# Splitting the completion semaphore of the adjacency stores, and moving the degree matmuls among the first weight transposes

A Trainium2 kernel in raw Bass, reviewed for correctness before it was run.

## The reference

~~~python
import numpy as np
import jax
import jax.numpy as jnp
def _softmax(x, axis=-1):
    return jax.nn.softmax(x, axis=axis)
def _gelu(x):
    return jax.nn.gelu(x, approximate=True)
def _silu(x):
    return jax.nn.silu(x)
def _sigmoid(x):
    return jax.nn.sigmoid(x)
def _layernorm(x, axis=-1, eps=1e-05):
    m = jnp.mean(x, axis=axis, keepdims=True)
    v = jnp.var(x, axis=axis, keepdims=True)
    return (x - m) / jnp.sqrt(v + eps)
def _scatter_add(tgt, idx, src, axis=0):
    return tgt.at[idx].add(src)
def _segment_sum(src, seg, n):
    return jax.ops.segment_sum(src, seg, n)
kernel_name = 'mk_gps_d1_gnn_r8_0c7856'
def setup_inputs(seed: int=0):
    np.random.seed(seed)
    _w = jnp.asarray
    def _rec_inputs():
        import jax
        import jax.numpy as jnp
        _gk = jax.random.key(seed)
        x = -0.0003019 + 1 * jax.random.normal(jax.random.fold_in(_gk, 1), (1250, 1024), jnp.float32)
        src = jax.random.randint(jax.random.fold_in(_gk, 2), (40000,), 0, 1250, jnp.int32)
        dst = jnp.minimum((1250 * jax.random.uniform(jax.random.fold_in(_gk, 3), (40000,)) ** 2.0).astype(jnp.int32), 9999)
        _o = jnp.argsort(dst, stable=True)
        src = src[_o]
        dst = dst[_o]
        return (x, src, dst)
    x, src, dst = _rec_inputs()
    def _L0_gnn_setup():
        import jax, jax.numpy as jnp
        import numpy as np
        N = 2500
        E = 40000
        D_IN = 1024
        D_OUT = 1024
        key = jax.random.key(seed)
        k1, k2, k3, k4 = jax.random.split(key, 4)
        x = jax.random.normal(k1, (N, D_IN), dtype=jnp.float32)
        edge_index = jax.random.randint(k2, (2, E), 0, N, dtype=jnp.int64)
        W = jax.random.normal(k3, (D_OUT, D_IN), dtype=jnp.float32) * (1.0 / np.sqrt(D_IN))
        b = jax.random.normal(k4, (D_OUT,), dtype=jnp.float32) * 0.01
        return {'x': x, 'edge_index': edge_index, 'W': W, 'b': b}
    _L0_gnn_all = _L0_gnn_setup()
    _L0_gnn_in = {k: v for k, v in _L0_gnn_all.items() if k in ('W', 'b')}
    del _L0_gnn_all
    def _L0_mix_setup():
        import jax, jax.numpy as jnp
        import numpy as np
        B, N, C, H = (4, 1024, 1024, 16)
        D = C // H
        key = jax.random.key(seed)
        k1, k2, k3 = jax.random.split(key, 3)
        scale_in = 1.0 / np.sqrt(C)
        return {'x': jax.random.normal(k1, (B, N, C), dtype=jnp.float32), 'w_qkv': jax.random.normal(k2, (C, 3 * C), dtype=jnp.float32) * scale_in, 'b_qkv': jnp.zeros((3 * C,), dtype=jnp.float32), 'w_proj': jax.random.normal(k3, (C, C), dtype=jnp.float32) * scale_in, 'b_proj': jnp.zeros((C,), dtype=jnp.float32)}
    _L0_mix_all = _L0_mix_setup()
    _L0_mix_in = {k: v for k, v in _L0_mix_all.items() if k in ('w_qkv', 'b_qkv', 'w_proj', 'b_proj')}
    del _L0_mix_all
    def _L0_ffn_setup():
        import jax, jax.numpy as jnp
        import numpy as np
        BLOCK = 32
        W_BITS = 4
        ACT_BITS = 16
        def act_qdq(x):
            qmax = 2.0 ** (ACT_BITS - 1) - 1.0
            scale = jnp.maximum(jnp.max(jnp.abs(x)) / qmax, 1e-12)
            return jnp.clip(jnp.round(x / scale), -qmax - 1.0, qmax) * scale
        def fixed_qdq_u16(x):
            scale = 1.0 / 65536.0
            return jnp.clip(jnp.round(x / scale), 0.0, 65535.0) * scale
        def lpbq_dequant(w):
            O, I = w.shape
            qmax = 2.0 ** (W_BITS - 1) - 1.0
            wb = w.reshape(O, I // BLOCK, BLOCK)
            s = jnp.maximum(jnp.max(jnp.abs(wb), axis=-1, keepdims=True) / qmax, 1e-12)
            wq = jnp.clip(jnp.round(wb / s), -qmax - 1.0, qmax) * s
            return wq.reshape(O, I)
        key = jax.random.key(seed)
        k1, k2, k3, k4 = jax.random.split(key, 4)
        B, S, H, I = (2, 512, 1024, 384)
        x = jax.random.normal(k1, (B, S, H), jnp.float32)
        w_gate = jax.random.normal(k2, (I, H), jnp.float32) * 0.02
        w_up = jax.random.normal(k3, (I, H), jnp.float32) * 0.02
        w_down = jax.random.normal(k4, (H, I), jnp.float32) * 0.02
        return {'x': x, 'w_gate': w_gate, 'w_up': w_up, 'w_down': w_down}
    _L0_ffn_all = _L0_ffn_setup()
    _L0_ffn_in = {k: v for k, v in _L0_ffn_all.items() if k in ('w_gate', 'w_up', 'w_down')}
    del _L0_ffn_all
    return {'x': x, 'src': src, 'dst': dst, 'L0_gnn_W': _L0_gnn_in['W'], 'L0_gnn_b': _L0_gnn_in['b'], 'L0_mix_w_qkv': _L0_mix_in['w_qkv'], 'L0_mix_b_qkv': _L0_mix_in['b_qkv'], 'L0_mix_w_proj': _L0_mix_in['w_proj'], 'L0_mix_b_proj': _L0_mix_in['b_proj'], 'L0_ffn_w_gate': _L0_ffn_in['w_gate'], 'L0_ffn_w_up': _L0_ffn_in['w_up'], 'L0_ffn_w_down': _L0_ffn_in['w_down']}
def reference(x, src, dst, L0_gnn_W, L0_gnn_b, L0_mix_w_qkv, L0_mix_b_qkv, L0_mix_w_proj, L0_mix_b_proj, L0_ffn_w_gate, L0_ffn_w_up, L0_ffn_w_down):
    import jax
    import jax.numpy as jnp
    def _L0_gnn_ref(x, edge_index, W, b):
        import jax, jax.numpy as jnp
        import numpy as np
        N = 2500
        E = 40000
        D_IN = 1024
        D_OUT = 1024
        num_nodes = x.shape[0]
        self_idx = jnp.arange(num_nodes, dtype=edge_index.dtype)
        ei = jnp.concatenate([edge_index, jnp.stack([self_idx, self_idx], axis=0)], axis=1)
        row, col = (ei[0], ei[1])
        h = jnp.einsum('nd,od->no', x, W) + b
        deg = jnp.zeros((num_nodes,), dtype=h.dtype).at[row].add(1.0)
        deg_inv_sqrt = deg ** (-0.5)
        norm = deg_inv_sqrt[row] * deg_inv_sqrt[col]
        msg = norm[:, None] * h[col]
        out = jax.ops.segment_sum(msg, row, num_segments=num_nodes)
        return out
    def _L0_mix_ref(x, w_qkv, b_qkv, w_proj, b_proj):
        import jax, jax.numpy as jnp
        import numpy as np
        B, N, C, H = (4, 1024, 1024, 16)
        D = C // H
        Bx, Nx, Cx = x.shape
        qkv = x @ w_qkv + b_qkv
        qkv = qkv.reshape(Bx, Nx, 3, H, D)
        qkv = jnp.transpose(qkv, (2, 0, 3, 1, 4))
        q, k, v = (qkv[0], qkv[1], qkv[2])
        q = jax.nn.elu(q) + 1.0
        k = jax.nn.elu(k) + 1.0
        kv = jnp.einsum('bhnd,bhne->bhde', k, v)
        out = jnp.einsum('bhnd,bhde->bhne', q, kv)
        z = 1.0 / (jnp.einsum('bhnd,bhd->bhn', q, k.sum(axis=2)) + 1e-08)
        out = out * z[..., None]
        out = jnp.transpose(out, (0, 2, 1, 3)).reshape(Bx, Nx, Cx)
        out = out @ w_proj + b_proj
        return out
    def _L0_ffn_ref(x, w_gate, w_up, w_down):
        import jax, jax.numpy as jnp
        import numpy as np
        BLOCK = 32
        W_BITS = 4
        ACT_BITS = 16
        def act_qdq(x):
            qmax = 2.0 ** (ACT_BITS - 1) - 1.0
            scale = jnp.maximum(jnp.max(jnp.abs(x)) / qmax, 1e-12)
            return jnp.clip(jnp.round(x / scale), -qmax - 1.0, qmax) * scale
        def fixed_qdq_u16(x):
            scale = 1.0 / 65536.0
            return jnp.clip(jnp.round(x / scale), 0.0, 65535.0) * scale
        def lpbq_dequant(w):
            O, I = w.shape
            qmax = 2.0 ** (W_BITS - 1) - 1.0
            wb = w.reshape(O, I // BLOCK, BLOCK)
            s = jnp.maximum(jnp.max(jnp.abs(wb), axis=-1, keepdims=True) / qmax, 1e-12)
            wq = jnp.clip(jnp.round(wb / s), -qmax - 1.0, qmax) * s
            return wq.reshape(O, I)
        x = act_qdq(x)
        up = act_qdq(x @ lpbq_dequant(w_up).T)
        gate = act_qdq(x @ lpbq_dequant(w_gate).T)
        sig = fixed_qdq_u16(jax.nn.sigmoid(gate))
        gate = act_qdq(gate * sig)
        o = act_qdq(gate * up)
        return o @ lpbq_dequant(w_down).T
    edge_index = jnp.stack([src, dst])
    xn = _layernorm(x, axis=-1)
    x = x + _L0_gnn_ref(xn, edge_index, L0_gnn_W, L0_gnn_b) + _L0_mix_ref(xn[None], L0_mix_w_qkv, L0_mix_b_qkv, L0_mix_w_proj, L0_mix_b_proj)[0]
    x = x + _L0_ffn_ref(_layernorm(x, axis=-1)[None], L0_ffn_w_gate, L0_ffn_w_up, L0_ffn_w_down)[0]
    return x
_drawn_inputs = setup_inputs
def setup_inputs(seed=0):
    import zlib
    import numpy as np
    out = dict(_drawn_inputs(seed))
    spreads = {'L0_mix_b_qkv': (0.0, 0.1), 'L0_mix_b_proj': (0.0, 0.1)}
    factors = {'L0_gnn_b': 6.066}
    for name, (base, spread) in spreads.items():
        noise = np.random.default_rng([zlib.crc32(name.encode()), seed]).standard_normal(out[name].shape)
        drawn = base * np.exp(spread * noise) if base else spread * noise
        out[name] = jnp.asarray(drawn.astype(out[name].dtype))
    for name, factor in factors.items():
        out[name] = (out[name] * factor).astype(out[name].dtype)
    return out
~~~

## The kernel before

This version passed the check below.

Parts that the change does not touch are left out, as marked.

~~~python
from contextlib import ExitStack
import concourse.bass as bass
from concourse import mybir
F32 = mybir.dt.float32
F32R = mybir.dt.float32r
F16 = mybir.dt.float16
BF16 = mybir.dt.bfloat16
I32 = mybir.dt.int32
ALU = mybir.AluOpType
ACT = mybir.ActivationFunctionType
AX = mybir.AxisListType
ds = bass.ds
MAGIC = 1.5 * 2.0 ** 23
QMAX = 32767.0
WMAX = 7.0
FLOOR = 1e-12
def gps_layer(nc, x, src, dst, w_gnn, b_gnn, w_qkv, b_qkv, w_proj, b_proj, w_gate, w_up, w_down, out):
    N, D = x.shape
    P = 125
    T = N // P
    KD = D // 128
    E = src.shape[0]
    Q = 4
    G = E // (P * Q)
    HC = 512
    NH, HD = 16, 64
    HK = HC // 2
    NPAIR = NH // 2
    I = w_up.shape[0]
    KI = I // 128
    CW = 418
    CS = (N - CW) // 2
    NC = 3
    BLK = 32
    NB = D // BLK
    AW = [(0, 417), (417, 417), (834, 416)]
    assert T * P == N and G * Q * P == E and G <= 128 and CS * 2 + CW == N and CS % 2 == 0
    top = [(nc.sbuf_base + 31) // 32 * 32]
    def size(shape, dt):
        width = 2 if dt in (F16, BF16) else 4
        for n in shape[1:]:
            width *= n
# ... lines 43 to 46 left out
    def place(name, shape, dt, at=None):
        return nc.alloc_sbuf_tensor_at(name, shape, dt, offset=region(size(shape, dt)) if at is None else at)
    def pack(at, end, *tensors):
        made = []
# ... lines 51 to 55 left out
    RX = region(T * D * 4)
    R1 = region(T * D * 4)
    R2 = region(T * D * 4)
    RA = region(size([P, T, N], F32))
    RW = region(2 * KD * HC * 4)
    end = top[0]
    Q1 = R2 + 2 * KD * N * 4
    X = place("X", [P, T, D], F32, RX)
    xn = place("xn", [P, T, D], F32, R1)
    (Ei, Ef) = pack(R2, RA,
        ("Ei", [G, 2, Q * P], I32), ("Ef", [G, 2, Q * P], F32))
    Ac = place("Ac", [P, T, N], F32, RA)
    (S1H, D1H, iota16, eT, gp1, rev, ov, ovt, zrow, zerob) = pack(RW, end,
        ("S1H", [P, Q, N], BF16), ("D1H", [P, Q, 128], BF16),
        ("iota16", [P, N], F16), ("eT", [P, G, 2, Q], F32),
        ("gp1", [T, G], F32), ("rev", [T, G], F32), ("ov", [T, G], F32), ("ovt", [T, G], F32),
        ("zrow", [P, 418], BF16), ("zerob", [P, 128], BF16))
    (xTh, xTl, RK, L) = pack(R2, RW,
        ("xTh", [128, KD, N], F32R), ("xTl", [128, KD, N], F32R),
        ("RK", [128, 2, 2, HC], F32),
        ("L", [128, NPAIR // 2, 128], F32))
    (WAh, WAl) = pack(RW, end, ("WAh", [128, KD, HC], F32R), ("WAl", [128, KD, HC], F32R))
    (WBh, WBl, hst) = pack(R1, R2, ("WBh", [128, KD, HC], F32R), ("WBl", [128, KD, HC], F32R),
        ("hst", [P, 4, HC], F32))
    WS = [(WAh, WAl), (WBh, WBl)]
    (wr, bg, fr, FSh, FSl, Dacc) = pack(RX, R1,
        ("wr", [128, 2, D], F32),
        ("bg", [P, D], F32),
        ("fr", [128, 2, D], F32),
        ("FSh", [128, KD, 128], F32R), ("FSl", [128, KD, 128], F32R),
        ("Dacc", [P, N], F32))
    KV = place("KV", [P, T, HC], F32, RX)
    (tmp, bkv) = pack(R1 - (2 * D + 4 * HK) * 4, R1,
        ("tmp", [P, 4, HK], F32),
        ("bkv", [P, 2 * D], F32))
    (Q0h, Q0l) = pack(RX, R1, ("Q0h", [128, NPAIR // 2, N], F32R), ("Q0l", [128, NPAIR // 2, N], F32R))
    (Q1h, Q1l) = pack(R1, R2, ("Q1h", [128, NPAIR // 2, N], F32R), ("Q1l", [128, NPAIR // 2, N], F32R))
    QS = [(Q0h, Q0l), (Q1h, Q1l)]
    (Q0u, Q0v) = pack(RX, R1, ("Q0u", [128, NPAIR // 2, N], F32), ("Q0v", [128, NPAIR // 2, N], F32))
    (Q1u, Q1v) = pack(R1, R2, ("Q1u", [128, NPAIR // 2, N], F32), ("Q1v", [128, NPAIR // 2, N], F32))
    QF = [(Q0u, Q0v), (Q1u, Q1v)]
    (MBh, MBl, xs, bp) = pack(R2, RA, ("MBh", [128, NPAIR, HC], F32R), ("MBl", [128, NPAIR, HC], F32R),
        ("xs", [P, 3, HC], F32), ("bp", [P, HC], F32))
    MS = [(place("MAh", [128, NPAIR, HC], F32R, RW), place("MAl", [128, NPAIR, HC], F32R, RW + KD * HC * 4)), (MBh, MBl)]
    Ar = place("Ar", [P, T, N], F32R, RA)
    X1 = place("X1", [P, T, D], F32, R2)
    HS = [pack(r, r + T * D * 4, (f"hs{n}h", [P, T, HC], F32R), (f"hs{n}l", [P, T, HC], F32R)) for n, r in enumerate((RX, R1))]
    hr = place("hr", [P, 8, HC], F32, RW)
    x2 = place("x2", [P, 2, D], F32, end - 2 * D * 4)
    x2T = place("x2T", [128, KD, N], F32, RX)
    xqh = place("xqh", [128, KD, N], F32R, RA)
    xql = place("xql", [128, KD, N], F32R, R1)
    (Wuh, Wul) = pack(RW, end - 2 * D * 4, ("Wuh", [128, KD, I], F32R), ("Wul", [128, KD, I], F32R))
    (Wgh, Wgl, up) = pack(RX, R1, ("Wgh", [128, KD, I], F32R), ("Wgl", [128, KD, I], F32R), ("up", [128, KI, N], F32))
    (gate, sig) = pack(RW, end, ("gate", [128, KI, N], F32), ("sig", [128, KI, N], F32))
    (oh, ol) = pack(RA, RW, ("oh", [128, KI, N], F32R), ("ol", [128, KI, N], F32R))
    (Wdh, Wdl) = pack(R1, R2, ("Wdh", [128, KI, D], F32R), ("Wdl", [128, KI, D], F32R))
    ident = place("ident", [128, 128], F32)
    KVB = place("KVB", [128, NPAIR, 128], F32)
    mask = place("mask", [128, 128], F32)
    ones = place("ones", [128, 2], F32)
    b8 = place("b8", [KD, 128], F32, R2 + 16384)
    bq = place("bq", [128, KD], F32)
    ksum = place("ksum", [128, NPAIR], F32)
    U = place("U", [T, T], F32, R2 + 17408)
    tb = place("tb", [T, 2], F32)
    cmm = place("cmm", [G, 2], F32)
    tl = place("tl", [T, 8], F32)
    bnd = place("bnd", [1, 3 * T + 2], I32)
    small = place("small", [128, 170], F32)
    bst = place("bst", [P, 2, 6], F32)
    bag = place("bag", [P, 2], F32)
    wmx = place("wmx", [128, 2, 2, NB], F32)
    assert top[0] <= nc.sbuf_usable_end, (top[0], nc.sbuf_usable_end)
    A_d = nc.dram_tensor("A_d", [N, N], F32, kind="Internal").ap()
    h_d = nc.dram_tensor("h_d", [N, D], F32, kind="Internal").ap()
    y_d = nc.dram_tensor("y_d", [N, D], F32, kind="Internal").ap()
    W_d = nc.dram_tensor("W_d", [3, 2, 128, 3 * D], F32, kind="Internal").ap()
    s1 = small[0:P, 0:T]; negm = small[0:P, T:2 * T]; s2 = small[0:P, 2 * T:3 * T]
    rstd = small[0:P, 3 * T:4 * T]; nmr = small[0:P, 4 * T:5 * T]
    deg = small[0:P, 5 * T:6 * T]; dis = small[0:P, 6 * T:7 * T]
    mhalf = small[0:P, 7 * T:8 * T]
    var2 = small[0:P, 8 * T:9 * T]; rstd2 = small[0:P, 9 * T:10 * T]
    nmr2 = small[0:P, 10 * T:11 * T]; m2 = small[0:P, 11 * T:12 * T]
    amax = small[:, 120:140]
    gmax = small[:, 140:150]
    sc = small[:, 150:170]
    CONSTS = 18
    GJ = 8
    FJ = 9
    AFTER = dict(zip((0, 1, 3, 4, 5, 7, 8, 10, 11, 12, 14, 15, 16), range(4, GJ + FJ)))
    QUANT = dict(zip((0, 2, 4, 6, 7, 9, 10, 12, 13), range(GJ, GJ + FJ)))
    SPLIT0 = {9: 0, 13: 1, 17: 2, 18: 3}
    SCALED = (7, 9)
    NQ = 2 * NC * 4
    PIECE = [(0, CW), (CW, CS), (CW + CS, CS)]
    def weight_tile(n):
        if n < GJ:
            b, loads = n % 2, n // 2 + 1
        else:
            b = (2, 3, 0, 1)[(n - GJ) % 4]
            loads = (n - GJ) // 4 + 1 + (GJ // 2 if b < 2 else 0)
        return (wr, fr)[b // 2][:, b % 2, :], b, 16 * loads
    ctx = ExitStack()
    with ctx:
        bank = [ctx.enter_context(nc.psum_tensor(f"bank{i}", [128, 512], F32)) for i in range(8)]
        def sem(name):
            return ctx.enter_context(nc.semaphore(name))
        s_consts = sem("consts")
        s_ld_e = sem("ld_e")
        s_ld_x = sem("ld_x")
        s_ld_bq = sem("ld_bq")
        s_ef = sem("ef")
        s_cmm_ready = sem("cmm_ready")
        s_e_tr = sem("e_tr")
        s_eT_ready = sem("eT_ready")
        s_rng_mm = sem("rng_mm")
        s_rng_ready = sem("rng_ready")
        s_row_mm = sem("row_mm")
        s_bnd_ready = sem("bnd_ready")
        s_oh_ready = sem("oh_ready")
        s_oh_free = sem("oh_free")
        s_a_mm = sem("a_mm")
        s_a_ev = sem("a_ev")
        s_self_loops = sem("self_loops")
        s_d_acc = sem("d_acc")
        s_a_st = sem("a_st")
        s_deg_mm = sem("deg_mm")
        s_deg_cp = sem("deg_cp")
        s_dmax = sem("dmax")
        s_dmax_all = sem("dmax_all")
        s_flag = sem("flag")
        s_dis_ready = sem("dis_ready")
        s_sum1 = sem("sum1")
        s_mean1 = sem("mean1")
        s_sum2 = sem("sum2")
        s_rstd_ready = sem("rstd_ready")
        s_xn_ready = sem("xn_ready")
        s_tr_mm = sem("tr_mm")
        s_tr_hi = sem("tr_hi")
        s_tr_lo = sem("tr_lo")
        s_ld_j0 = sem("ld_j0")
        s_ld_j1 = sem("ld_j1")
        s_ld_j2 = sem("ld_j2")
        s_ld_j3 = sem("ld_j3")
        s_ld_bg = sem("ld_bg")
        s_wt_mm = sem("wt_mm")
        s_wt_hi = sem("wt_hi")
        s_wt_lo = sem("wt_lo")
        s_f_st = sem("f_st")
        s_h_mm = sem("h_mm")
        s_h_b = sem("h_b")
        s_hst0 = sem("hst0")
        s_hst1 = sem("hst1")
        s_hst2 = sem("hst2")
        s_hst3 = sem("hst3")
        s_fq = sem("fq")
        s_f_ready = sem("f_ready")
# ... lines 214 to 311 left out
        def _(sp):
# ... lines 313 to 317 left out
            sp.dma_start(X[:], x.rearrange("(t p) d -> p t d", p=P)).then_inc(s_ld_x, 16)
            def piece(n):
                c, kp = divmod(n, 4)
                if n >= 2 and n - 2 < 24:
                    sp.wait_ge(s_sp_lo, n - 1)
                elif n >= 2:
                    sp.wait_ge(s_m_mm, 2 * (n - 2 - 24 + 1))
                for half in range(2):
                    if c < 4:
                        w = wk[:, 2 * kp:2 * kp + 2, D * (1 + half) + HK * c:D * (1 + half) + HK * (c + 1)]
                    else:
                        c0 = HC * (c % 2) + HK * half
                        w = (wk if c < 6 else wp)[:, 2 * kp:2 * kp + 2, c0:c0 + HK]
                    sp.dma_start(RK[:, n % 2, :, HK * half:HK * (half + 1)], w).then_inc(s_ld_k[n % 2], 16)
            sp.wait_ge(s_xn_ready, T)
            sp.dma_start(bg[:], b_gnn.partition_broadcast(P)).then_inc(s_ld_bg, 16)
            down = w_down.rearrange("(p a) i -> p (a i)", p=128)
            for n in range(GJ + FJ):
                f = n - GJ
                to, b, _loads = weight_tile(n)
                if f < 0:
                    rows = w_gnn[128 * n:128 * (n + 1), :]
                elif f < 3:
                    rows = down[:, D * f:D * (f + 1)]
                else:
                    w, a = divmod(f - 3, KI)
                    rows = (w_gate, w_up)[w][128 * a:128 * (a + 1), :]
                if n == 2:
                    for t in range(T):
                        sp.wait_ge(s_self_loops, t + 1)
                        sp.dma_start(A_d[P * t:P * (t + 1), :], Ac[:, t, :]).then_inc(s_a_st, 16)
                if 2 <= n < GJ:
                    sp.wait_ge(s_wt_mm, 2 * (n - 1))
                elif f in (2, 3) or f >= 4:
                    sp.wait_ge(s_wt_mm, 2 * (n - 3))
                sp.dma_start(to, rows).then_inc(s_ld_j[b], 16)
                if f == 3:
                    sp.wait_ge(s_a_st, 16 * T)
                    piece(0)
                    piece(1)
                    sp.wait_ge(s_deg_mm, 1)
                    sp.dma_start(bkv[:], b_qkv[D:3 * D].partition_broadcast(P)).then_inc(s_ld_bk, 16)
                if f in (7, 8):
                    piece(f - 5)
            for n in range(4, 28):
                piece(n)
            xt = x.rearrange("(t p) d -> t p d", p=P)
            yt = y_d.rearrange("(t p) d -> t p d", p=P)
            ht = h_d.rearrange("(t p) d -> t p d", p=P)
            sp.wait_ge(s_q_mm, NQ)
            sp.dma_start(bp[:], b_proj[cols(0)].partition_broadcast(P)).then_inc(s_ld_bp, 16)
            for i in range(3):
                sp.dma_start(xs[:, i, :], xt[i][:, cols(0)]).then_inc(s_xs[i], 16)
            for n in range(28, 32):
                piece(n)
            def gnn_features(n):
                if n >= 8:
                    sp.wait_ge(s_hs_lo, n - 7)
                sp.dma_start(hr[:, n % 8, :], ht[n % T][:, cols(n // T)]).then_inc(s_hr[n % 8], 16)
            for i in range(3, 2 * T):
                if i == T:
                    sp.wait_ge(s_m_mm, 2 * NPAIR)
                    sp.dma_start(Ar[:].bitcast(F32), A_d.rearrange("(t p) n -> p t n", p=P)).then_inc(s_ld_a, 16)
                    sp.wait_ge(s_p_ev, T)
                    sp.dma_start(bp[:], b_proj[cols(1)].partition_broadcast(P)).then_inc(s_ld_bp, 16)
                if i == T + 4:
                    sp.wait_ge(s_p_mm, T)
                    for n in range(4):
# ... lines 386 to 416 left out
        def _(pool):
# ... lines 418 to 422 left out
            const(pool.memset(U[:], 1.0))
            const(pool.memset(ones[:], 1.0))
            const(pool.memset(small[:], 0.0))
            const(pool.memset(KVB[:], 0.0))
            const(pool.memset(zrow[:], 0.0))
            const(pool.memset(zerob[:], 0.0))
            const(pool.iota(iota16[:], pattern=[[1, N]], base=0, channel_multiplier=0, allow_small_or_imprecise_dtypes=True))
            const(pool.iota(gp1[:], pattern=[[1, G]], base=1, channel_multiplier=0, allow_small_or_imprecise_dtypes=True))
            const(pool.iota(rev[:], pattern=[[-1, G]], base=G, channel_multiplier=0, allow_small_or_imprecise_dtypes=True))
            const(pool.iota(tb[:, 0:1], pattern=[[0, 1]], base=0, channel_multiplier=P, allow_small_or_imprecise_dtypes=True))
            const(pool.iota(tb[:, 1:2], pattern=[[0, 1]], base=P - 1, channel_multiplier=P, allow_small_or_imprecise_dtypes=True))
            pool.wait_ge(s_consts, 13)
            const(pool.affine_select(out=ident[:], in_=ident[:], compare_op=ALU.not_equal, fill=1.0, base=0, pattern=[[-1, 128]], channel_multiplier=1))
# ... lines 436 to 449 left out
            pool.wait_ge(s_xn_ready, T)
            pool.memset(Dacc[:], 0.0).then_inc(s_d_acc, 1)
            with pool.Fori(0, T) as t:
                pool.wait_ge(s_a_ev, t + 3)
                own = Ac[:, ds(t, 1), ds(P * t, P)].rearrange("p a n -> p (a n)")
                pool.tensor_tensor(own, own, ident[0:P, 0:P], ALU.add).then_inc(s_self_loops, 1)
                pool.wait_ge(s_self_loops, t + 1)
                pool.wait_ge(s_d_acc, t + 1)
                pool.tensor_tensor(Dacc[:], Dacc[:], Ac[:, ds(t, 1), :].rearrange("p a n -> p (a n)"), ALU.add).then_inc(s_d_acc, 1)
            pool.wait_ge(s_deg_cp, 2)
            pool.tensor_tensor(dis, deg, mhalf, ALU.pow).then_inc(s_dis_ready, 1)
# ... lines 461 to 463 left out
            for i in range(2 * T):
# ... lines 465 to 467 left out
                if n >= GJ:
# ... lines 469 to 471 left out
                    for part, t in enumerate((FSh, FSl)):
                        if f < 3:
                            to = W_d[0, part][:, D * f:D * (f + 1)].rearrange("p (k n) -> p k n", n=128)
                        else:
                            w, a = divmod(f - 3, KI)
                            to = W_d[1 + w, part].rearrange("p (k n) -> p k n", n=I)[:, :, 128 * a:128 * (a + 1)]
# ... lines 478 to 667 left out
        def _(dve):
# ... lines 669 to 676 left out
            for i in range(2):
                dve.tensor_copy(eT[:, :, i, :], bank[6 + i][0:P, 0:Q * G].rearrange("p (q g) -> p g q", q=Q)).then_inc(s_eT_ready, 1)
            dve.tensor_copy(bq[:], bank[7][:, Q * G:Q * G + KD]).then_inc(s_deg_cp, 1)
            dve.wait_ge(s_rng_mm, 1)
            dve.tensor_scalar(ovt[:], bank[0][0:T, 0:G], tb[:, 1:2], None, ALU.is_le).then_inc(s_rng_ready, 1)
# ... lines 682 to 692 left out
            dve.tensor_scalar(tl[:, 3:4], tl[:, 2:3], float(G - 2), None, ALU.min).then_inc(s_rng_ready, 1)
            dve.wait_ge(s_rng_ready, 8)
            dve.tensor_scalar(tl[:, 4:5], tl[:, 3:4], 2.0, None, ALU.add).then_inc(s_rng_ready, 1)
            dve.wait_ge(s_rng_ready, 9)
            dve.tensor_tensor(tl[:, 5:6], tl[:, 1:2], tl[:, 4:5], ALU.max).then_inc(s_rng_ready, 1)
            dve.wait_ge(s_rng_ready, 10)
            dve.tensor_tensor(tl[:, 6:7], tl[:, 5:6], tl[:, 3:4], ALU.subtract).then_inc(s_rng_ready, 1)
            dve.wait_ge(s_row_mm, 1)
            dve.tensor_copy(ovt[0:1, 0:3 * T], bank[2][0:1, 0:3 * T]).then_inc(s_rng_ready, 1)
            dve.wait_ge(s_rng_ready, 12)
            dve.tensor_tensor(ov[0:1, 0:T], ovt[0:1, 0:T], ovt[0:1, T:2 * T], ALU.subtract).then_inc(s_rng_ready, 1)
            dve.tensor_copy(bnd[0:1, T:3 * T], ovt[0:1, T:3 * T]).then_inc(s_bnd_ready, 1)
            dve.wait_ge(s_rng_ready, 13)
            dve.tensor_scalar(bnd[0:1, 0:T], ov[0:1, 0:T], float(G), None, ALU.add).then_inc(s_bnd_ready, 1)
            dve.wait_ge(s_bnd_ready, 2)
            dve.sem_inc(s_oh_free, Q)
            dve.sem_inc(s_a_ev, 2)
            dve.sem_inc(s_kvt_a, 4)
            dve.sem_inc(s_kvt_d, 2)
            dve.wait_ge(s_eT_ready, 2)
            with dve.Fori(0, T) as t:
                first = dve.value_load(bnd[0:1, ds(t, 1)], min_val=0, max_val=2 * G)
                begin = dve.value_load(bnd[0:1, ds(t + T, 1)], min_val=0, max_val=G * T)
                last = dve.value_load(bnd[0:1, ds(t + 2 * T, 1)], min_val=2, max_val=G * T)
                with dve.Fori(begin, last) as step:
                    g = dve.snap(nc.s_assert_within(step + first - G, 0, G - 1, skip_runtime_bounds_check_because='the steps of a tile take groups from its first to its last'))
                    for q in range(Q):
                        dve.wait_ge(s_oh_free, step * Q + q + 1)
                        dve.tensor_scalar(D1H[:, q, 0:P], iota16[:, ds(t * P, P)], eT[:, ds(g, 1), 0, q], None, ALU.is_equal)
                        dve.tensor_scalar(S1H[:, q, :], iota16[:], eT[:, ds(g, 1), 1, q], None, ALU.is_equal).then_inc(s_oh_ready, 1)
            dve.wait_ge(s_a_st, 16 * T)
            n = 0
            for k in range(KD):
                for a in range(0, T, 4):
                    w = P * min(4, T - a)
                    dve.wait_ge(s_tr_hi, n + 1)
                    dve.tensor_tensor(xTl[:, k, P * a:P * a + w], bank[(6 + n) % 8][:, 0:w], f32(xTh[:, k, P * a:P * a + w]), ALU.subtract).then_inc(s_tr_lo, 1)
                    n += 1
            dve.wait_ge(s_deg_mm, 1)
            dve.tensor_copy(deg, bank[0][0:P, 0:T]).then_inc(s_deg_cp, 1)
            dve.wait_ge(s_deg_cp, 2)
            dve.tensor_reduce(gmax[0:P, 9:10], deg, AX.X, ALU.max).then_inc(s_dmax, 1)
            cq = [0]
            def link(i):
                cq[0] += 1
                i.then_inc(s_fq, 1)
                dve.wait_ge(s_fq, cq[0])
            def quantise_weight(n):
                w, b, loads = weight_tile(n)
                w3 = w.rearrange("p (b e) -> p b e", e=BLK)
                scales = wmx[:, n % 2, 0, :]
                inverse = wmx[:, n % 2, 1, :]
                dve.wait_ge(s_ld_j[b], loads)
                if n >= GJ + 2:
                    dve.wait_ge(s_f_ready, n - GJ - 1)
                link(dve.tensor_reduce(scales, w3, AX.X, ALU.max, apply_absolute_value=True))
                link(dve.tensor_scalar(scales, scales, 1.0 / WMAX, FLOOR, ALU.mult, ALU.max))
                link(dve.reciprocal(inverse, scales))
                link(dve.tensor_tensor(w3, w3, inverse.unsqueeze(2).to_broadcast([128, NB, BLK]), ALU.mult))
                link(dve.tensor_scalar(w, w, MAGIC, MAGIC, ALU.add, ALU.subtract))
                link(dve.tensor_scalar(w, w, WMAX, -WMAX - 1.0, ALU.min, ALU.max))
            def low(n):
                for u in (2 * n, 2 * n + 1):
# ... lines 756 to 758 left out
                    if n < GJ:
                        h, a = divmod(n, 4)
                        at = (slice(0, 128), slice(b, b + 4), slice(128 * a, 128 * (a + 1)))
                        dve.tensor_tensor(WS[1 - h][1][at], ps, f32(WS[1 - h][0][at]), ALU.subtract).then_inc(s_wt_lo, 1)
                    else:
                        if u % 2 == 0 and n > GJ:
                            dve.wait_ge(s_f_st, 32 * (n - GJ))
# ... lines 766 to 867 left out
            for i in range(2 * T):
# ... lines 869 to 875 left out
                if h == 1:
# ... lines 877 to 886 left out
                    if t >= 1:
                        dve.wait_ge(s_x2_ready, t)
                        dve.tensor_reduce(amax[0:P, t - 1:t], x2[0:P, (t - 1) % 2, :], AX.X, ALU.max, apply_absolute_value=True).then_inc(s_x2_max, 1)
            dve.wait_ge(s_x2_ready, T)
            dve.tensor_reduce(amax[0:P, T - 1:T], x2[0:P, (T - 1) % 2, :], AX.X, ALU.max, apply_absolute_value=True).then_inc(s_x2_max, 1)
            dve.wait_ge(s_x2_max, T)
            cc = [0]
# ... lines 894 to 924 left out
            def maximum(t, i):
                sweep(lambda c, at: dve.tensor_reduce(amax[:, c:c + 1], t[:, :, at], AX.XY, ALU.max, apply_absolute_value=True))
                dve.wait_ge(s_sweep, NC * passes[0])
                dve.tensor_reduce(amax[:, 10 + i:11 + i], amax[:, 0:NC], AX.X, ALU.max).then_inc(s_am2, 1)
                dve.wait_ge(s_am2, i + 1)
            for c, (a, w) in enumerate(PIECE):
                dve.wait_ge(s_u_ev, KI * (c + 1))
                dve.tensor_reduce(amax[:, c:c + 1], up[:, :, a:a + w], AX.XY, ALU.max, apply_absolute_value=True).then_inc(s_sweep, 1)
            passes[0] = 1
            dve.wait_ge(s_sweep, NC)
# ... lines 935 to 940 left out
            for c, (a, w) in enumerate(PIECE):
                dve.wait_ge(s_u_ev, KI * (NC + c + 1))
                dve.tensor_reduce(amax[:, c:c + 1], gate[:, :, a:a + w], AX.XY, ALU.max, apply_absolute_value=True).then_inc(s_sweep, 1)
            passes[0] += 1
            dve.wait_ge(s_sweep, NC * passes[0])
# ... lines 946 to 948 left out
            def to_integers(scale, n, finish):
                for c, (a, w) in enumerate(PIECE):
                    v = gate[:, :, a:a + w]
                    if c == 0:
                        dve.tensor_scalar(v, v, scale, MAGIC, ALU.mult, ALU.add).then_inc(s_gate_i, 1)
                        dve.wait_ge(s_gate_i, 4 * n + 1)
                    else:
                        dve.wait_ge(s_gate_r, 2 * n + c)
                    dve.tensor_scalar(v, v, MAGIC + QMAX, MAGIC, ALU.min, ALU.subtract).then_inc(s_gate_i, 1)
# ... lines 958 to 988 left out
            for t in range(T):
                for h in range(2):
                    n = 2 * t + h
                    at = X1[:, t, :].rearrange("r (p a) -> r a p", a=KD)[:, 4 * h:4 * h + 4, :]
                    dve.wait_ge(s_dn_mm, n + 1)
                    dve.scalar_tensor_tensor(out=at, in0=bank[n % 8][0:P, :].rearrange("r (a p) -> r a p", a=4), scalar=sc[0:P, 8:9], in1=at, op0=ALU.mult, op1=ALU.add).then_inc(s_dn_ev, 1)
        @block.tensor
        def _(pe):
# ... lines 997 to 1001 left out
            pe.wait_ge(s_ld_bq, 16)
            pe.transpose(bank[7][:, Q * G:Q * G + KD], b8[:], ident[0:KD, 0:KD]).then_inc(s_e_tr, 1)
            pe.wait_ge(s_cmm_ready, 2)
            for i in range(2):
                m = pe.matmul(bank[i][0:T, 0:G], cmm[:, i:i + 1].to_broadcast([G, T]), ident[0:G, 0:G], start=True, stop=True)
            m.then_inc(s_rng_mm, 1)
            pe.wait_ge(s_rng_ready, 11)
            pe.matmul(bank[2][0:1, 0:T], tl[:, 3:4], ident[0:T, 0:T], start=True, stop=True)
            pe.matmul(bank[2][0:1, T:2 * T], tl[:, 6:7], U[:], start=True, stop=True)
            pe.matmul(bank[2][0:1, 2 * T:3 * T], tl[:, 6:7], U[:], start=True, stop=False)
            pe.matmul(bank[2][0:1, 2 * T:3 * T], tl[:, 6:7], ident[0:T, 0:T], start=False, stop=True).then_inc(s_row_mm, 1)
            pe.wait_ge(s_bnd_ready, 2)
            with pe.Fori(0, T // 2) as tt:
                for par in range(2):
# ... lines 1016 to 1019 left out
                    for b, (a, w) in enumerate(AW):
                        pe.matmul(bank[3 * par + b][0:P, 0:w], zerob[:, 0:P], zrow[:, 0:w], start=True, stop=False, skip_group_check=True)
                    with pe.Fori(begin, last) as step:
                        for q in range(Q):
                            pe.wait_ge(s_oh_ready, step * Q + q + 1)
                            for b, (a, w) in enumerate(AW):
                                m = pe.matmul(bank[3 * par + b][0:P, 0:w], D1H[:, q, 0:P], S1H[:, q, a:a + w], start=False, stop=False, skip_group_check=True)
                            m.then_inc(s_oh_free, 1)
                    for b, (a, w) in enumerate(AW):
                        m = pe.matmul(bank[3 * par + b][0:P, 0:2], zerob[:, 0:P], zrow[:, 0:2], start=False, stop=True, skip_group_check=True)
                    m.then_inc(s_a_mm, 1)
            def product(to, terms, count, more=False, begun=False):
                last = -1 if more else len(terms) * count - 1
                n = 0
                for k in range(count):
                    for left, right in terms:
                        m = pe.matmul(to, left(k), right(k), start=(n == 0 and not begun), stop=(n == last))
                        n += 1
                return m
            pe.wait_ge(s_xn_ready, T)
            n = 0
            for k in range(KD):
                for a in range(0, T, 4):
                    if n in (2, 5):
                        pe.wait_ge(s_a_ev, T + 1 + n // 5)
                    if n >= 8:
                        pe.wait_ge(s_tr_lo, n - 7)
                    for t in range(a, min(a + 4, T)):
                        m = pe.transpose(bank[(6 + n) % 8][:, P * (t - a):P * (t - a + 1)], xn[:, t, 128 * k:128 * (k + 1)], ident[0:P, 0:P])
                    m.then_inc(s_tr_mm, 1)
                    n += 1
            pe.wait_ge(s_tr_lo, n)
            pe.wait_ge(s_d_acc, T + 1)
            for t in range(T):
                m = pe.matmul(bank[0][0:P, t:t + 1], Dacc[:, P * t:P * (t + 1)], ones[0:P, 0:1], start=True, stop=True)
            m.then_inc(s_deg_mm, 1)
            def transposed_weights(n):
                rows, b, loads = weight_tile(n)
                if n < GJ:
                    pe.wait_ge(s_ld_j[b], loads)
                else:
                    pe.wait_ge(s_f_ready, n - GJ + 1)
                for u in (2 * n, 2 * n + 1):
                    if u >= 4:
                        pe.wait_ge(s_wt_lo, u - 3)
                    for q in range(4):
                        b = 4 * (u % 2) + q
                        m = pe.transpose(bank[4 + u % 4][:, 128 * q:128 * (q + 1)], rows[:, 128 * b:128 * (b + 1)], ident[:])
                    m.then_inc(s_wt_mm, 1)
            for n in range(4):
                transposed_weights(n)
            pe.wait_ge(s_deg_cp, 2)
            for i in range(2 * T):
                h, t = divmod(i, T)
                if t == 0:
                    pe.wait_ge(s_wt_lo, 8 * (h + 1))
                if i >= 4:
                    pe.wait_ge(s_h_b, i - 3)
                Wh, Wl = WS[1 - h]
                product(bank[i % 4][0:P, :], (
                    (lambda k: xTh[:, k, P * t:P * (t + 1)], lambda k: Wh[:, k, :]),
                    (lambda k: xTh[:, k, P * t:P * (t + 1)], lambda k: Wl[:, k, :]),
                    (lambda k: xTl[:, k, P * t:P * (t + 1)], lambda k: Wh[:, k, :])), KD).then_inc(s_h_mm, 1)
                if i in AFTER:
                    transposed_weights(AFTER[i])
            pe.wait_ge(s_wt_lo, 2 * (GJ + FJ))
            def kv_tiles(j, tiles):
                Wh, Wl = WS[1 - j % 2]
                for t in tiles:
                    pe.wait_ge(s_sp_lo, j * 4 + 4)
                    pe.wait_ge(s_kv_free, j * T + t + 1)
                    product(bank[t % 5][0:P, :], (
                        (lambda k: xTh[:, k, P * t:P * (t + 1)], lambda k: Wh[:, k, :]),
                        (lambda k: xTh[:, k, P * t:P * (t + 1)], lambda k: Wl[:, k, :]),
                        (lambda k: xTl[:, k, P * t:P * (t + 1)], lambda k: Wh[:, k, :])), KD).then_inc(s_kv_mm, 1)
            def kv_products(j):
                pe.wait_ge(s_kv_ready, (j + 1) * T + 2)
                pe.wait_ge(s_kvt_a, j * 4 + 4)
                pe.wait_ge(s_kvt_d, j * 2 + 2)
                for pr in range(2):
                    for t in range(T):
                        pe.matmul(bank[5 + pr][:, 0:128], KV[:, t, HK + 128 * pr:HK + 128 * (pr + 1)], KV[:, t, 128 * pr:128 * (pr + 1)], start=(t == 0), stop=(t == T - 1))
                    for t in range(T):
                        m = pe.matmul(bank[5 + pr][:, 128:129], KV[:, t, 128 * pr:128 * (pr + 1)], ones[0:P, 0:1], start=(t == 0), stop=(t == T - 1))
                m.then_inc(s_kvt_mm, 1)
            def query_tile(i):
# ... lines 1106 to 1111 left out
                product(bank[m][:, 0:CW], (
                    (lambda k: Wh[:, k, 128 * m:128 * (m + 1)], lambda k: xTh[:, k, CS * c:CS * c + CW]),
                    (lambda k: Wh[:, k, 128 * m:128 * (m + 1)], lambda k: xTl[:, k, CS * c:CS * c + CW]),
                    (lambda k: Wl[:, k, 128 * m:128 * (m + 1)], lambda k: xTh[:, k, CS * c:CS * c + CW])), KD).then_inc(s_q_mm, 1)
            kv_tiles(0, range(2))
            for j in range(4):
                kv_tiles(j, range(2, T))
                if j < 3:
                    kv_tiles(j + 1, range(2))
                else:
                    pe.wait_ge(s_kv_free, 4 * T + 2)
                    query_tile(0)
                    query_tile(1)
                kv_products(j)
            def denominators(i):
# ... lines 1127 to 1130 left out
                if i >= 2:
                    pe.wait_ge(s_q_dp, i - 1)
                pe.matmul(bank[4 + i % 2][:, o:CW], L[:, m, :], QF[half][0][:, m, CS * c + o:CS * c + CW], start=True, stop=True).then_inc(s_q_den, 1)
            query_tile(2)
            pe.wait_ge(s_kvt_d, 10)
# ... lines 1136 to 1142 left out
            def matrix(i):
                h, p = divmod(i, NPAIR)
                n = 24 + i // 2
                if i < 4:
                    pe.wait_ge(s_q_r, NQ - 3 + i)
                else:
                    pe.wait_ge(s_m_lo, i - 3)
                if i % 2 == 0:
                    pe.wait_ge(s_ld_k[n % 2], 32 * (n // 2 + 1))
                pe.matmul(bank[i % 4][:, :], KVB[:, p, :], RK[:, n % 2, p % 2, :], start=True, stop=True).then_inc(s_m_mm, 1)
            for i in range(3):
                matrix(i)
# ... lines 1155 to 1205 left out
            for g in range(2):
                Wh, Wl = ((Wuh, Wul), (Wgh, Wgl))[g]
                pe.wait_ge((s_ld_wu, s_ld_wg)[g], 32)
                for c in range(NC):
# ... lines 1210 to 1216 left out
                    for i in range(KI):
                        n = (g * NC + c) * KI + i
                        if n >= 8:
                            pe.wait_ge(s_u_ev, n - 7)
                        product(bank[n % 8][:, 0:CW], high(i), KD, more=True)
                    if g == 0:
                        pe.wait_ge(s_xq_lo, 2 * (c + 1))
                    for i in range(KI):
                        n = (g * NC + c) * KI + i
                        product(bank[n % 8][:, 0:CW], low(i), KD, begun=True).then_inc(s_u_mm, 1)
            pe.wait_ge(s_ld_wd, 32)
            pe.wait_ge(s_u_ev, 2 * KI * NC)
            Wh, Wl = [w[:].rearrange("p k n -> p (k n)").rearrange("p (a b n) -> p a b n", b=KI, n=128) for w in (Wdh, Wdl)]
            for t0 in range(0, T, 2):
# ... lines 1231 to 1233 left out
                for t, h in four:
# ... lines 1235 to 1237 left out
                    product(bank[i % 8][0:P, :], (
                        (lambda k: oh[:, k, P * t:P * (t + 1)], lambda k: Wh[:, 4 * h:4 * h + 4, k, :]),
                        (lambda k: oh[:, k, P * t:P * (t + 1)], lambda k: Wl[:, 4 * h:4 * h + 4, k, :])), KI, more=True)
                pe.wait_ge(s_o_lo, reach)
                for t, h in four:
                    i = 2 * t + h
                    product(bank[i % 8][0:P, :], (
                        (lambda k: ol[:, k, P * t:P * (t + 1)], lambda k: Wh[:, 4 * h:4 * h + 4, k, :]),), KI, begun=True).then_inc(s_dn_mm, 1)
_INS = ["x", "src", "dst", "L0_gnn_W", "L0_gnn_b", "L0_mix_w_qkv", "L0_mix_b_qkv", "L0_mix_w_proj", "L0_mix_b_proj",
        "L0_ffn_w_gate", "L0_ffn_w_up", "L0_ffn_w_down"]
def kernel(**inputs):
# ... lines 1249 to 1254 left out
    for name in _INS:
        a = _np.ascontiguousarray(inputs[name])
        arrays[f"in_{name}"] = a
        args.append(nc.dram_tensor(f"in_{name}", a.shape, _mybir.dt.from_np(a.dtype), kind="ExternalInput").ap())
    out = nc.dram_tensor("out_x", inputs["x"].shape, _mybir.dt.float32, kind="ExternalOutput").ap()
# ... lines 1260 to 1263 left out
~~~

## The change

The low halves of the transposed features (`xTl`) share SBUF with only the first tiles of the adjacency matrix `Ac`. VectorE should therefore wait for those tiles' stores alone, and the remaining stores get their own semaphore `s_a_st2`. On TensorE, the first two GNN weight tiles are transposed before the degree matmuls, so the PE does useful work while Pool finishes the row-sum accumulator `Dacc`. Both changes aim to remove stalls in the opening phase without altering any arithmetic.

~~~diff
--- before.py
+++ after.py
@@ -145,8 +145,9 @@
     FJ = 9
     AFTER = dict(zip((0, 1, 3, 4, 5, 7, 8, 10, 11, 12, 14, 15, 16), range(4, GJ + FJ)))
     QUANT = dict(zip((0, 2, 4, 6, 7, 9, 10, 12, 13), range(GJ, GJ + FJ)))
     SPLIT0 = {9: 0, 13: 1, 17: 2, 18: 3}
+    TL = -(-(R2 + 2 * KD * N * 4 - RA) // (N * 4))
     SCALED = (7, 9)
     NQ = 2 * NC * 4
     PIECE = [(0, CW), (CW, CS), (CW + CS, CS)]
     def weight_tile(n):
@@ -179,8 +180,9 @@
         s_a_ev = sem("a_ev")
         s_self_loops = sem("self_loops")
         s_d_acc = sem("d_acc")
         s_a_st = sem("a_st")
+        s_a_st2 = sem("a_st2")
         s_deg_mm = sem("deg_mm")
         s_deg_cp = sem("deg_cp")
         s_dmax = sem("dmax")
         s_dmax_all = sem("dmax_all")
@@ -344,16 +346,17 @@
                     rows = (w_gate, w_up)[w][128 * a:128 * (a + 1), :]
                 if n == 2:
                     for t in range(T):
                         sp.wait_ge(s_self_loops, t + 1)
-                        sp.dma_start(A_d[P * t:P * (t + 1), :], Ac[:, t, :]).then_inc(s_a_st, 16)
+                        sp.dma_start(A_d[P * t:P * (t + 1), :], Ac[:, t, :]).then_inc(s_a_st if t < TL else s_a_st2, 16)
                 if 2 <= n < GJ:
                     sp.wait_ge(s_wt_mm, 2 * (n - 1))
                 elif f in (2, 3) or f >= 4:
                     sp.wait_ge(s_wt_mm, 2 * (n - 3))
                 sp.dma_start(to, rows).then_inc(s_ld_j[b], 16)
                 if f == 3:
-                    sp.wait_ge(s_a_st, 16 * T)
+                    sp.wait_ge(s_a_st, 16 * TL)
+                    sp.wait_ge(s_a_st2, 16 * (T - TL))
                     piece(0)
                     piece(1)
                     sp.wait_ge(s_deg_mm, 1)
                     sp.dma_start(bkv[:], b_qkv[D:3 * D].partition_broadcast(P)).then_inc(s_ld_bk, 16)
@@ -719,9 +722,9 @@
                     for q in range(Q):
                         dve.wait_ge(s_oh_free, step * Q + q + 1)
                         dve.tensor_scalar(D1H[:, q, 0:P], iota16[:, ds(t * P, P)], eT[:, ds(g, 1), 0, q], None, ALU.is_equal)
                         dve.tensor_scalar(S1H[:, q, :], iota16[:], eT[:, ds(g, 1), 1, q], None, ALU.is_equal).then_inc(s_oh_ready, 1)
-            dve.wait_ge(s_a_st, 16 * T)
+            dve.wait_ge(s_a_st, 16 * TL)
             n = 0
             for k in range(KD):
                 for a in range(0, T, 4):
                     w = P * min(4, T - a)
@@ -1047,13 +1050,8 @@
                     for t in range(a, min(a + 4, T)):
                         m = pe.transpose(bank[(6 + n) % 8][:, P * (t - a):P * (t - a + 1)], xn[:, t, 128 * k:128 * (k + 1)], ident[0:P, 0:P])
                     m.then_inc(s_tr_mm, 1)
                     n += 1
-            pe.wait_ge(s_tr_lo, n)
-            pe.wait_ge(s_d_acc, T + 1)
-            for t in range(T):
-                m = pe.matmul(bank[0][0:P, t:t + 1], Dacc[:, P * t:P * (t + 1)], ones[0:P, 0:1], start=True, stop=True)
-            m.then_inc(s_deg_mm, 1)
             def transposed_weights(n):
                 rows, b, loads = weight_tile(n)
                 if n < GJ:
                     pe.wait_ge(s_ld_j[b], loads)
@@ -1065,10 +1063,17 @@
                     for q in range(4):
                         b = 4 * (u % 2) + q
                         m = pe.transpose(bank[4 + u % 4][:, 128 * q:128 * (q + 1)], rows[:, 128 * b:128 * (b + 1)], ident[:])
                     m.then_inc(s_wt_mm, 1)
-            for n in range(4):
-                transposed_weights(n)
+            pe.wait_ge(s_tr_lo, 3 * KD)
+            transposed_weights(0)
+            transposed_weights(1)
+            pe.wait_ge(s_d_acc, T + 1)
+            for t in range(T):
+                m = pe.matmul(bank[0][0:P, t:t + 1], Dacc[:, P * t:P * (t + 1)], ones[0:P, 0:1], start=True, stop=True)
+            m.then_inc(s_deg_mm, 1)
+            transposed_weights(2)
+            transposed_weights(3)
             pe.wait_ge(s_deg_cp, 2)
             for i in range(2 * T):
                 h, t = divmod(i, T)
                 if t == 0:
~~~

## The check

The check is the build for the chip, then a run in the instruction-level simulator with its race detector on. The run must end, and the outputs must be finite and agree with the reference within bounds. The ways it can end:

A. it passes
B. a data race: two accesses to the same memory (SBUF, PSUM or DRAM) that nothing orders, a PSUM bank conflict among them
C. a semaphore race: a wait that different increments can meet, or an increment or clear that is not ordered with a wait and can change what the wait sees
D. deadlock or hang: instructions wait on each other for ever, whether the build finds the cycle, the simulator stops, or the run times out
E. NaN or inf turns up in an output or on the way
F. wrong values: finite, but they differ from the reference by more than the check allows
G. a read of memory that was never written or still holds another tile's data, or an access out of bounds
H. the build refuses the kernel: no space, an operand or instruction that the hardware rules do not allow, or a check of the builder such as low-precision accumulation
I. the chip stops the program with an error

## The review, before the run

**Layout.** `xTh` is 8·1250·4 = 40000 bytes, so `xTl` spans R2+40000 to R2+80000. `RA` is R2+40960. `TL` = ceil(39040/5000) = 8, so `xTl` covers `Ac` tiles 0..6 and most of tile 7. Tile 7 spans R2+75960 to R2+80960, and `xTl[:, 7, 240:]` lies on it. Tile 6 lies under `xTl[:, 6, 240:]` and `xTl[:, 7, 0:240]`. The count 8 is right as a statement of overlap.

**Readers of `Ac` tiles 0..7.** Besides Pool's in-place diagonal add, there are two, and the new wait must cover both.
- The stores on SP are covered. Eight DMAs add 16 each to `s_a_st`, and DVE waits for 128, the full count.
- Pool's row sum also reads them: `pool.tensor_tensor(Dacc[:], Dacc[:], Ac[:, ds(t, 1), :]...)`.

In trip t, Pool runs the diagonal add, which increments `s_self_loops`. It then waits for `s_self_loops` t+1 and `s_d_acc` t+1, and only then starts the `Dacc` add. SP stores tile t as soon as `s_self_loops` reaches t+1.

*Old order.* `s_a_st` at 160 needs the store of tile 9, hence the diagonal add of trip 9. Pool issues that after trip 8's `pool.wait_ge(s_d_acc, t + 1)`, which demands 9: the memset plus the adds of trips 0..7. All reads of tiles 0..7 were therefore finished before DVE wrote `xTl`.

*New order.* `s_a_st` at 128 needs only the store of tile 7, hence `s_self_loops` at 8, raised by trip 7's diagonal add. The `Dacc` add that reads tile 7 comes after that instruction in Pool's program. The latest `s_d_acc` wait behind it is trip 6's, for 7, which covers the adds of trips 0..5. So the read of tile 7 is unordered with DVE's writes for k = 7 (n = 21..23). The read of tile 6 rests on Pool program order alone.

**Other paths to DVE.** Each subtraction also waits for `s_tr_hi`. Behind it are PE transposes that wait on `s_xn_ready`, `s_a_ev` and `s_tr_lo`, none of which carries the `Dacc` adds in the code shown. PE's `pe.wait_ge(s_d_acc, T + 1)` comes after all 24 groups of transposes. No visible edge closes the gap.

In time, the tile 7 read should end long before DVE reaches k = 7: a 625 KB store and 21 subtractions come first. Values would probably be right, but a detector that follows semaphores should report the pair.

**Checked and found safe.**
- `s_a_st2`: two stores, wait for 32. SP waits for both semaphores before `piece(0)` writes `RK` over tiles 7..9, and before the later load of `Ar` from `A_d`.
- The `RK` loads against the `Dacc` adds of tiles 7..9: SP first waits `s_wt_mm` ≥ 16, which PE reaches after `s_d_acc` 11.
- `pe.wait_ge(s_tr_lo, 3 * KD)` is 24, equal to the old `n`, so banks 4..7 are free for weight units u = 0..3.
- The degree matmuls use bank 0. `s_deg_cp` 2 still precedes the first GNN product there.
- Deadlock: units 0..3 need no `s_wt_lo`, so PE reaches the degree matmuls. DVE's wait for `s_deg_mm` comes before its first `low`, and unit 4, the first to need `s_wt_lo`, follows the degree matmuls.
- `bkv` over `Dacc` is still held by `sp.wait_ge(s_deg_mm, 1)`. `tmp` follows later PE work.
- `WBh` over `xn`: the weight transposes still follow every transpose of `xn` on PE.
- Arithmetic, shapes and dtypes are unchanged.

**Least trusted place:** `dve.wait_ge(s_a_st, 16 * TL)`, against Pool's `Dacc` reads of tiles 6 and 7. The remaining doubt is an ordering edge in the omitted ScalarE code, or a detector that does not flag accesses far apart in time.

Chances: A 14%, B 78%, C 2%, D 2%, E 0.5%, F 2%, G 0.5%, H 0.5%, I 0.5%.

Forecast: B.

## The result

The version failed with a data race.

~~~text
RaceCondition: Single-core race (core 0)
WRITE(xTl_65) without proper synchronization with prior op READ(Ac_53) which is Pool instruction #43, but this WRITE is only synchronized with Pool instructions through #42.
Prior Instruction I-466 :  PL TensorTensor out=[dt.float32@Dacc_78_set:[[1250, 125], [1, 1250]]] in=[dt.float32@Dacc_78_set:[[1250, 125], [1, 1250]], dt.float32@Ac_53_set:R[Pool_tmp_469][[12500, 125], [1, 1250]]] op=AluOpType.add  update:S[d_acc]++1
Current Instruction I-1820 : DVE TensorTensor wait:S[tr_hi]>=22 out=[dt.float32r@xTl_65_set+8750:[[10000, 128], [1, 500]]] in=[dt.float32@bank3_set:[[512, 128], [1, 500]], dt.float32@xTh_64_set+8750:[[10000, 128], [1, 500]]] op=AluOpType.subtract  update:S[tr_lo]++1
~~~

## The repair

A later version passed the same check. Against the failing version:

~~~diff
--- before.py
+++ after.py
@@ -718,18 +718,19 @@
                 begin = dve.value_load(bnd[0:1, ds(t + T, 1)], min_val=0, max_val=G * T)
                 last = dve.value_load(bnd[0:1, ds(t + 2 * T, 1)], min_val=2, max_val=G * T)
                 with dve.Fori(begin, last) as step:
                     g = dve.snap(nc.s_assert_within(step + first - G, 0, G - 1, skip_runtime_bounds_check_because='the steps of a tile take groups from its first to its last'))
                     for q in range(Q):
                         dve.wait_ge(s_oh_free, step * Q + q + 1)
                         dve.tensor_scalar(D1H[:, q, 0:P], iota16[:, ds(t * P, P)], eT[:, ds(g, 1), 0, q], None, ALU.is_equal)
                         dve.tensor_scalar(S1H[:, q, :], iota16[:], eT[:, ds(g, 1), 1, q], None, ALU.is_equal).then_inc(s_oh_ready, 1)
             dve.wait_ge(s_a_st, 16 * TL)
+            dve.wait_ge(s_d_acc, TL + 1)
             n = 0
             for k in range(KD):
                 for a in range(0, T, 4):
                     w = P * min(4, T - a)
                     dve.wait_ge(s_tr_hi, n + 1)
                     dve.tensor_tensor(xTl[:, k, P * a:P * a + w], bank[(6 + n) % 8][:, 0:w], f32(xTh[:, k, P * a:P * a + w]), ALU.subtract).then_inc(s_tr_lo, 1)
                     n += 1
             dve.wait_ge(s_deg_mm, 1)
             dve.tensor_copy(deg, bank[0][0:P, 0:T]).then_inc(s_deg_cp, 1)
~~~

## Why

**The fault.** The change narrows VectorE's wait before it fills `xTl` to `dve.wait_ge(s_a_st, 16 * TL)`. `TL` = 8 counts correctly which `Ac` tiles lie under `xTl`. What the narrower wait no longer covers in full is the second reader of those tiles, Pool's `pool.tensor_tensor(Dacc[:], Dacc[:], Ac[:, ds(t, 1), :]...)`.

**What the old count carried.** `16 * T` = 160 needs the store of tile 9. That store follows `s_self_loops` = 10, the diagonal add of trip 9. In Pool's program, trip 8's `pool.wait_ge(s_d_acc, t + 1)` comes before it and demands 9: one from the memset and eight from the adds of trips 0 to 7. All reads of tiles 0 to 7 were therefore complete.

**What the new count carries.** 128 needs the stores of tiles 0 to 7 alone, hence `s_self_loops` = 8, the diagonal add of trip 7. The `Dacc` add that reads tile 7 is the next compute instruction on Pool after it. In the code shown, nothing VectorE waits for before its writes to `xTl` comes after that add.

**Matching the message.** The write waits for `tr_hi` >= 22, so n = 21, k = 7, a = 0. Its offset 8750 is 7·1250. It covers bytes R2+75000 to R2+77000. Tile 7 starts at R2+40960+7·5000 = R2+75960, and `xTl` row k = 6 ends at R2+75000, so this is the first subtraction to touch tile 7.

The prior access is Pool's read for the `Dacc` add, #43, while the write is "only synchronized with Pool instructions through #42". That fits #42 as trip 7's diagonal add and #43 as trip 7's `Dacc` add. The address of the read is register-held, so this comes from the chain of waits and not from the printed text.

**The repair.** Its one added line is `dve.wait_ge(s_d_acc, TL + 1)`, a wait for 9. Only Pool's memset and adds raise `s_d_acc` in the code shown, and each add waits for the one before. Nine therefore means that the adds of trips 0 to 7 have completed. This is the same value the old wait implied, now stated directly. It is a real ordering of the reads before the overwrite, and not a way to quiet the checker. Tiles 8 and 9 do not lie under `xTl`, so their adds need no wait here.

**Not involved.** `s_a_st2`, SP's two waits before `piece(0)` and the move of the degree matmuls all stay as the change left them, and the repaired version passed.

**Not settled.** The run stopped at the race, so it does not show whether the values would have been wrong. The read of tile 6 had only Pool's program order before trip 7's diagonal add. The first write on tile 6 is n = 18 (R2+70000 to R2+72000, with the tile starting at R2+70960), and the report names only n = 21. This suggests that the detector accepts that order. The left-out ScalarE lines cannot be checked, but the message shows that they supplied no edge.

## On a chip

No semaphore wait would hold VectorE back on a chip either, since the Trainium skill's overview page says that the engines run in parallel and synchronise only through semaphores; an early write would put feature residues into the row sums in `Dacc`, and so into the degrees. In practice the margin looks wide: VectorE first needs the completed store of tile 7 and 21 subtractions, while the add takes a few microseconds by the GPSIMD page's timings. Harm is therefore possible but unlikely, and no chip run is shown.

## The review in hindsight

The review was right on the letter, the pair of instructions and the point of collision. The deciding step was to list every reader of `Ac` tiles 0 to 7, where the change considers only the stores, and then to trace both wait values back into Pool's loop. The value 160 passes behind trip 8's wait for `s_d_acc` 9; the value 128 stops at trip 7's diagonal add, one instruction short of the read.

It placed the unordered writes at "k = 7 (n = 21..23)", and the tool stopped at n = 21. It also kept timing apart from ordering: it judged that the values would probably be right and still forecast a report.

One caution proved weaker than the main point. The review listed tiles 6 and 7 together as doubtful, but the report names only the first write that reaches tile 7, which fits a detector that counts Pool's program order for tile 6.

## What to carry to other kernels

When a wait is narrowed to the subset of events it seems to need, list every reader and writer of the memory behind it, because a larger count may have ordered a second reader by accident. Trace the old and the new value back to the last instruction each one implies on every engine, and look at the instructions that follow it. Where any of them touches the buffer, wait for its completion on its own semaphore, as the repair does with `s_d_acc`.
